# A change to a kernel

A Trainium2 kernel in Tile for eight cores. Each change is traced through the code before it is run; then its result is given, and at the end why.

## The inputs

From the reference program:

~~~python
kernel_name = 'mk_decoder_preln_d1_seqx_r8_e9bd60'
~~~

The reference program's inputs, by name, type and shape, before any split over the cores:

~~~text
x: bfloat16 [16, 56, 512]
ctx_4096: bfloat16 [16, 1500, 512]
L0_attn_wq: bfloat16 [512, 512]
L0_attn_wk: bfloat16 [512, 128]
L0_attn_wv: bfloat16 [512, 128]
L0_attn_wo: bfloat16 [512, 512]
L0_xattn_Wq_d: bfloat16 [512, 64]
L0_xattn_W_qk: bfloat16 [64, 512]
L0_xattn_Wkv_d: bfloat16 [512, 32]
L0_xattn_Wv_u: bfloat16 [32, 512]
L0_ffn_gate: bfloat16 [8, 16]
L0_ffn_kernel: bfloat16 [512, 512]
L0_ffn_bias: bfloat16 [512]
L0_ffn_lora_A: bfloat16 [16, 32, 512]
L0_ffn_lora_B: bfloat16 [16, 512, 32]
L0_ffn_lora_A_shared: bfloat16 [32, 512]
L0_ffn_lora_B_shared: bfloat16 [512, 32]
~~~

## The kernel

This version passes the check below. Lines that stand in the diff are not repeated here, as marked.

~~~python
import concourse.bass as bass
import concourse.tile as tile
from concourse import mybir
from concourse.masks import make_identity
BF = mybir.dt.bfloat16
F32 = mybir.dt.float32
AF = mybir.ActivationFunctionType
OP = mybir.AluOpType
AX = mybir.AxisListType
CORES = ("core_a", "core_b", "hbm")
S = 56
D = 512
NK = 1500
NP = 125
NT = 12
EPS = 1e-5
def input_shard_spec():
    return {
        "x": (CORES, None, None),
        "ctx_4096": (CORES, None, None),
        "L0_ffn_gate": (CORES, None),
    }
def bc(ap, n):
    return ap.unsqueeze(1).to_broadcast([ap.shape[0], n, *ap.shape[1:]])
def kernel(tc, ins, outs):
    nc = tc.nc
    x, ctx = ins["x"], ins["ctx_4096"]
    out = outs[0]
    wq, wk, wv, wo = (ins["L0_attn_w" + c] for c in "qkvo")
    wqd, wqk = ins["L0_xattn_Wq_d"], ins["L0_xattn_W_qk"]
    wkvd, wvu = ins["L0_xattn_Wkv_d"], ins["L0_xattn_Wv_u"]
    gate, kern, bias = ins["L0_ffn_gate"], ins["L0_ffn_kernel"], ins["L0_ffn_bias"]
    la, lb = ins["L0_ffn_lora_A"], ins["L0_ffn_lora_B"]
    las, lbs = ins["L0_ffn_lora_A_shared"], ins["L0_ffn_lora_B_shared"]
    with (
        tc.sbuf_pool(name="w", bufs=1) as W,
        tc.sbuf_pool(name="a", bufs=1) as A,
        tc.sbuf_pool(name="r", bufs=3) as R,
        tc.psum_pool(name="ps", bufs=2) as P,
# ... lines 40 to 97 stand in the diff
            nc.gpsimd.affine_select(
                out=mneg[64 * b : 64 * b + 64],
                in_=mneg[64 * b : 64 * b + 64],
                compare_op=OP.is_ge,
                fill=-1e30,
                base=0,
# ... lines 104 to 153 stand in the diff
                    qkv[:, 0, rep * 128 : rep * 128 + 128],
                    wq_r[:, rep, k],
                    xnT[:, k],
# ... lines 157 to 189 stand in the diff
                            sp[64 * b : 64 * b + S, a2, e * 224 : e * 224 + 224],
                            kT[32 * a : 32 * a + 32, e, 64 * b : 64 * b + S],
                            qT[32 * a : 32 * a + 32, :, 64 * b : 64 * b + S],
                            start=False,
                            stop=True,
                            tile_position=(32 * a, 64 * b),
                            skip_group_check=True,
                        )
            nc.scalar.activation(
                pS[:, 4 * half : 4 * half + 4].rearrange("p (a e) r i -> p a (e r i)", e=2),
                sp[:, :, 0:448],
# ... lines 201 to 272 stand in the diff
                qx_p[:, m], wqk2[:, m].rearrange("k t j l -> k (t j l)"), cqT[:], start=True, stop=True
            )
# ... lines 275 to 287 stand in the diff
                        tp[:, t, k, 0:NP],
# ... lines 289 to 299 stand in the diff
                    nc.tensor.matmul(cn[:, t], cT[:, t, k], wkvd_s[:, k], start=k == 0, stop=k == 3)
            nc.vector.tensor_copy(
                ckv[b][:, 2 * p : 2 * p + 2],
                cn[:].unsqueeze(2).to_broadcast([128, 2, 2, 32]),
            )
            ct = P.tile([128, 128], BF, tag="tp")
            nc.tensor.transpose(
# ... lines 307 to 455 stand in the diff
~~~

## The check

Each version is built for the chip and then run in the instruction-level simulator with its race detector on. The run must end, and the outputs must be finite and agree with the reference within bounds. A version can fail by a data race, a semaphore race, a deadlock, NaN or inf, wrong values, a read of memory that it has not written, or a refusal by the build. The simulator fills memory that was never written with NaN and refuses most reads of bytes that still belong to an earlier tile. Tile gives a tile its slot at its first write; tiles of one tag take their slots in the order in which the code first writes them, while other ready work may be reordered; a deadlock over slots is found when the kernel is built.

## Change 1, to the kernel above

~~~diff
--- before.py
+++ after.py
@@ -40,58 +40,43 @@
         tc.psum_pool(name="pq", bufs=1) as Q,
     ):
         xt = A.tile([128, D], BF, name="xt")
-        nc.sync.dma_start(xt[0:S], x[0])
+        nc.vector.memset(xt[96:128], 0.0)
+        xf = x.flatten_outer() if hasattr(x, "flatten_outer") else x.rearrange("b i d -> (b i) d")
+        nc.sync.dma_start(xt[0:64], xf[0:64])
         nc.scalar.dma_start(xt[64 : 64 + S], x[1])
-        nc.gpsimd.dma_start(xt[S:64], x[0, 0:8])
-        nc.gpsimd.dma_start(xt[64 + S : 128], x[0, 0:8])
         wq_s = W.tile([128, 4, D], BF, name="wq_s")
         wk_s = W.tile([128, 4, 128], BF, name="wk_s")
         wv_s = W.tile([128, 4, 128], BF, name="wv_s")
         wo_s = W.tile([128, 4, D], BF, name="wo_s")
+        nc.sync.dma_start(wk_s[:], wk.rearrange("(p k) n -> p k n", k=4))
         nc.sync.dma_start(wq_s[:], wq.rearrange("(p k) n -> p k n", k=4))
-        nc.sync.dma_start(wk_s[:], wk.rearrange("(p k) n -> p k n", k=4))
-        nc.sync.dma_start(wv_s[:], wv.rearrange("(p k) n -> p k n", k=4))
+        nc.scalar.dma_start(wv_s[:], wv.rearrange("(p k) n -> p k n", k=4))
+        nc.scalar.preload_act_table_set("natural_log_exp_and_others")
         wkvd_s = W.tile([128, 4, 32], BF, name="wkvd_s")
-        nc.gpsimd.dma_start(wkvd_s[:], wkvd.rearrange("(k p) n -> p k n", k=4))
+        nc.sync.dma_start(wkvd_s[:], wkvd.rearrange("(k p) n -> p k n", k=4))
         cx = [A.tile([128, NT, D], BF, name=f"cx{b}") for b in range(2)]
         def load_ctx(eng, b, t0, t1):
             eng.dma_start(
                 cx[b][:NP, t0:t1], ctx[b].rearrange("(p t) d -> p t d", t=NT)[:, t0:t1]
             )
         load_ctx(nc.sync, 0, 0, 4)
-        nc.sync.dma_start(wo_s[:], wo.rearrange("(p k) n -> p k n", k=4))
-        wqd_s = W.tile([128, 4, 64], BF, name="wqd_s")
-        nc.gpsimd.dma_start(wqd_s[:], wqd.rearrange("(k p) n -> p k n", k=4))
-        wqk_s = W.tile([64, D], BF, name="wqk_s")
-        nc.gpsimd.dma_start(wqk_s[:], wqk[:, :])
         load_ctx(nc.sync, 0, 4, 8)
+        nc.sync.dma_start(wo_s[:], wo.rearrange("(k p) n -> p k n", k=4))
         load_ctx(nc.sync, 0, 8, 12)
         load_ctx(nc.sync, 1, 0, 6)
         load_ctx(nc.sync, 1, 6, 12)
         kern_s = W.tile([128, 4, D], BF, name="kern_s")
-        nc.sync.dma_start(kern_s[:], kern.rearrange("(k p) n -> p k n", k=4))
         la_s = W.tile([128, 4, D], BF, name="la_s")
         nc.sync.dma_start(la_s[:], la.rearrange("(k n) r i -> (n r) k i", k=4))
         lb_s = W.tile([128, 64, 32], BF, name="lb_s")
         nc.sync.dma_start(lb_s[:], lb.rearrange("n (a b) r -> (n a) b r", a=8))
-        aa = W.tile([64, D], BF, name="aa")
-        nc.gpsimd.dma_start(aa[32:64], las[:, :])
-        bs_s = W.tile([128, 4, 32], BF, name="bs_s")
-        nc.gpsimd.dma_start(bs_s[:], lbs.rearrange("(k p) r -> p k r", k=4))
-        wvu_s = W.tile([128, D], BF, name="wvu_s")
-        for c in range(4):
-            nc.gpsimd.dma_start(wvu_s[32 * c : 32 * c + 32], wvu[:, :])
-        bias_s = W.tile([128, D], BF, name="bias_s")
-        nc.gpsimd.dma_start(bias_s[:], bias[:].unsqueeze(0).to_broadcast([128, D]))
-        g4 = W.tile([4, 4], BF, name="g4")
-        nc.gpsimd.dma_start(g4[:], gate[:, :].rearrange("o (k n) -> (o n) k", n=4))
-        g16 = W.tile([16, 1], BF, name="g16")
-        nc.gpsimd.dma_start(g16[:], gate[:, :].rearrange("o n -> n o"))
-        nc.scalar.preload_act_table_set("natural_log_exp_and_others")
+        nc.sync.dma_start(kern_s[:], kern.rearrange("(k p) n -> p k n", k=4))
         ident = W.tile([128, 128], BF, name="ident")
         make_identity(nc, ident[:])
         eps_t = W.tile([128, 1], F32, name="eps_t")
         nc.vector.memset(eps_t[:], EPS)
+        warm = W.tile([128, D], BF, name="warm")
+        nc.vector.memset(warm[:], 0.0)
         mneg = W.tile([128, S], BF, name="mneg")
         nc.gpsimd.memset(mneg[:], 0.0)
         for b in range(2):
@@ -104,50 +89,78 @@
                 pattern=[[1, S]],
                 channel_multiplier=-1,
             )
+        va = A.tile([128, 8, 17], BF, name="va")
+        nc.gpsimd.memset(va[:], 1.0)
+        zer = W.tile([128, 16, 17], BF, name="zer")
+        nc.gpsimd.memset(zer[:], 0.0)
         par = W.tile([128, 2], F32, name="par")
-        nc.gpsimd.memset(par[:], 0.0)
         par4 = W.tile([128, 4, 2, 16], BF, name="par4")
         nc.vector.tensor_copy(
             par4[:], ident[:].rearrange("p (a e d) -> p a e d", a=4, e=2)
         )
         nc.vector.tensor_reduce(par[:, 0:1], par4[:, :, 0, :], AX.XY, OP.add)
         nc.vector.tensor_reduce(par[:, 1:2], par4[:, :, 1, :], AX.XY, OP.add)
-        identf = W.tile([128, 128], F32, name="identf")
-        nc.vector.tensor_copy(identf[:], ident[:])
-        ones_f = W.tile([128, 64], F32, name="ones_f")
-        nc.vector.memset(ones_f[:], 1.0)
         ones32 = W.tile([128, 32], BF, name="ones32")
-        nc.vector.memset(ones32[:], 1.0)
-        zer = W.tile([128, 272], BF, name="zer")
-        nc.gpsimd.memset(zer[:], 0.0)
+        nc.gpsimd.memset(ones32[:], 1.0)
         cmean = W.tile([128, 128], BF, name="cmean")
         nc.gpsimd.memset(cmean[:], 1.0 / D)
+        cTs = [A.tile([128, 2, 4, 128], BF, name=f"cT{i}") for i in range(3)]
+        for cT in cTs:
+            nc.gpsimd.memset(cT[:, :, :, NP:128], 0.0)
+        wqd_s = W.tile([128, 4, 64], BF, name="wqd_s")
+        nc.gpsimd.dma_start(wqd_s[:], wqd.rearrange("(k p) n -> p k n", k=4))
+        wqk_s = W.tile([64, D], BF, name="wqk_s")
+        nc.gpsimd.dma_start(wqk_s[:], wqk[:, :])
+        g4 = W.tile([4, 4], BF, name="g4")
+        nc.gpsimd.dma_start(g4[:], gate[:, :].rearrange("o (k n) -> (o n) k", n=4))
+        g16 = W.tile([16, 1], BF, name="g16")
+        nc.gpsimd.dma_start(g16[:], gate[:, :].rearrange("o n -> n o"))
+        las_s = W.tile([128, D], BF, name="las_s")
+        nc.gpsimd.memset(las_s[32:128], 0.0)
+        nc.gpsimd.dma_start(las_s[0:32], las[:, :])
+        bsT = W.tile([128, D], BF, name="bsT")
+        nc.gpsimd.memset(bsT[:], 0.0)
+        bs_s = W.tile([128, 4, 32], BF, name="bs_s")
+        nc.gpsimd.dma_start(bs_s[:], lbs.rearrange("(k p) r -> p k r", k=4))
+        wvu_s = W.tile([128, D], BF, name="wvu_s")
+        for c in range(4):
+            nc.gpsimd.dma_start(wvu_s[32 * c : 32 * c + 32], wvu[:, :])
+        bias_s = W.tile([128, D], BF, name="bias_s")
+        nc.gpsimd.dma_start(bias_s[:], bias[:].unsqueeze(0).to_broadcast([128, D]))
+        wm = Q.tile([128, D], F32, tag="tx")
+        for _ in range(9):
+            nc.tensor.matmul(wm[:], warm[:, 0:128], warm[:], start=True, stop=True)
         def stats(src, tag):
+            n = src.shape[0]
             st = R.tile([128, 6], F32, tag="st")
-            nc.vector.bn_stats(st[:], src)
+            nc.vector.bn_stats(st[:n], src)
             mv = R.tile([128, 2], F32, tag="mv")
-            nc.vector.bn_aggr(mv[:], st[:])
+            nc.vector.bn_aggr(mv[:n], st[:n])
             lnv = R.tile([128, 1], F32, tag="lnv")
-            nc.scalar.activation(lnv[:], mv[:, 1:2], AF.Ln, bias=eps_t[:])
+            nc.scalar.activation(lnv[:n], mv[:n, 1:2], AF.Ln, bias=eps_t[:n])
             rs = A.tile([128, 1], F32, name="rs" + tag)
-            nc.scalar.activation(rs[:], lnv[:], AF.Exp, scale=-0.5)
+            nc.scalar.activation(rs[:n], lnv[:n], AF.Exp, scale=-0.5)
             return mv, rs
         mv1, r1 = stats(xt[:], "1")
         xn = A.tile([128, D], BF, name="xn")
         nc.vector.tensor_scalar(xn[:], xt[:], mv1[:, 0:1], r1[:], OP.subtract, OP.mult)
-        xnT_p = Q.tile([128, 4, 128], BF, tag="po")
+        xnT_p = Q.tile([128, 4, 128], BF, tag="pp")
         xnv = xn[:].rearrange("r (p k) -> r k p", k=4)
         for k in range(4):
             nc.tensor.transpose(xnT_p[:, k], xnv[:, k], ident[:])
         xnT = A.tile([128, 4, 128], BF, name="xnT")
         nc.vector.tensor_copy(xnT[:], xnT_p[:])
         wq_r = W.tile([128, 4, 4, 128], BF, name="wq_r")
-        for rep, eng in enumerate((nc.gpsimd.tensor_copy, nc.scalar.copy, nc.scalar.copy, nc.vector.tensor_copy)):
+        for rep, eng in enumerate((nc.scalar.copy, nc.vector.tensor_copy, nc.vector.tensor_copy, nc.gpsimd.tensor_copy)):
             eng(
                 wq_r[:, rep].rearrange("p k (g d) -> p k g d", d=16),
                 wq_s[:].rearrange("p k (g r d) -> p r k g d", r=4, d=16)[:, rep],
             )
         qkv = P.tile([128, 2, 512], F32, tag="sc")
+        for k in range(4):
+            nc.tensor.matmul(qkv[:, 1, 0:128], wk_s[:, k], xnT[:, k], start=k == 0, stop=k == 3)
+        for k in range(4):
+            nc.tensor.matmul(qkv[:, 1, 128:256], xnT[:, k], wv_s[:, k], start=k == 0, stop=k == 3)
         for rep in range(4):
             for k in range(4):
                 nc.tensor.matmul(
@@ -157,33 +170,29 @@
                     start=k == 0,
                     stop=k == 3,
                 )
-        for k in range(4):
-            nc.tensor.matmul(qkv[:, 1, 0:128], wk_s[:, k], xnT[:, k], start=k == 0, stop=k == 3)
-        for k in range(4):
-            nc.tensor.matmul(qkv[:, 1, 128:256], xnT[:, k], wv_s[:, k], start=k == 0, stop=k == 3)
-        qT = A.tile([128, 4, 128], BF, name="qT")
-        nc.scalar.copy(qT[:], qkv[:, 0].rearrange("p (r i) -> p r i", r=4))
         kT = A.tile([128, 2, 128], BF, name="kT")
         for e in range(2):
             nc.vector.tensor_scalar(kT[:, e], qkv[:, 1, 0:128], par[:, e : e + 1], None, OP.mult)
-        va = A.tile([128, 8, 17], BF, name="va")
-        nc.gpsimd.memset(va[:], 1.0)
         nc.vector.tensor_copy(
             va[:, :, 0:16], qkv[:, 1, 128:256].rearrange("p (g d) -> p g d", d=16)
         )
-        oa = Q.tile([128, 16, 17], F32, tag="po")
-        ob = Q.tile([128, 16, 17], F32, tag="pd")
-        oab = [oa, ob]
-        for o in oab:
-            nc.tensor.matmul(o[:], ident[:], zer[:].rearrange("p (h d) -> p h d", d=17), start=True, stop=True)
+        qT = A.tile([128, 4, 128], BF, name="qT")
+        qp = qkv[:, 0].rearrange("p (r i) -> p r i", r=4)
+        nc.scalar.copy(qT[:, 0:2], qp[:, 0:2])
+        nc.vector.tensor_copy(qT[:, 2:4], qp[:, 2:4])
         pS = A.tile([128, 8, 4, S], BF, name="pS")
-        for half in range(2):
+        at = A.tile([128, 32, 16], BF, name="at")
+        aT = A.tile([128, 4, 128], BF, name="aT")
+        x1_p = Q.tile([128, D], F32, tag="pp")
+        nc.tensor.matmul(x1_p[:], ident[:], xt[:], start=True, stop=False)
+        def scores(half):
             sp = P.tile([128, 2, 512], F32, tag="sc")
             for a2 in range(2):
+                nc.tensor.matmul(
+                    sp[:, a2, 0:448], ident[:], bc(mneg[:], 8), start=True, stop=True
+                )
+            for a2 in range(2):
                 a = 2 * half + a2
-                nc.tensor.matmul(
-                    sp[:, a2, 0:448], ident[:], bc(mneg[:], 8), start=True, stop=True
-                )
                 for e in range(2):
                     for b in range(2):
                         nc.tensor.matmul(
@@ -201,72 +210,73 @@
                 AF.Exp,
                 scale=0.25,
             )
-        for g in range(8):
-            for rep in range(4):
-                for b in range(2):
-                    nc.tensor.matmul(
-                        oab[g // 4][64 * b : 64 * b + S, (g % 4) * 4 + rep],
-                        pS[64 * b : 64 * b + S, g, rep],
-                        va[64 * b : 64 * b + S, g],
-                        start=False,
-                        stop=True,
-                        tile_position=(64 * b, 64 * b),
-                        skip_group_check=True,
-                    )
-        den_s = A.tile([128, 32], F32, name="den_s")
-        rec = A.tile([128, 32], F32, name="rec")
-        at = A.tile([128, 32, 16], BF, name="at")
-        for h in range(2):
-            nc.vector.tensor_scalar(
-                den_s[:, 16 * h : 16 * h + 16], oab[h][:, :, 16], 1e-30, None, OP.max
-            )
-            nc.vector.reciprocal(rec[:, 16 * h : 16 * h + 16], den_s[:, 16 * h : 16 * h + 16])
+        def values(half, o):
+            nc.tensor.matmul(o, ident[:], zer[:], start=True, stop=True)
+            for g in range(4 * half, 4 * half + 4):
+                for rep in range(4):
+                    for b in range(2):
+                        nc.tensor.matmul(
+                            o[64 * b : 64 * b + S, (g % 4) * 4 + rep],
+                            pS[64 * b : 64 * b + S, g, rep],
+                            va[64 * b : 64 * b + S, g],
+                            start=False,
+                            stop=True,
+                            tile_position=(64 * b, 64 * b),
+                            skip_group_check=True,
+                        )
+            den = R.tile([128, 16], F32, tag="den")
+            nc.vector.tensor_scalar(den[:], o[:, :, 16], 1e-30, None, OP.max)
+            rec = R.tile([128, 16], F32, tag="rec")
+            nc.vector.reciprocal(rec[:], den[:])
             nc.vector.tensor_tensor(
-                at[:, 16 * h : 16 * h + 16],
-                oab[h][:, :, 0:16],
-                rec[:, 16 * h : 16 * h + 16].unsqueeze(2).to_broadcast([128, 16, 16]),
+                at[:, 16 * half : 16 * half + 16],
+                o[:, :, 0:16],
+                rec[:].unsqueeze(2).to_broadcast([128, 16, 16]),
                 OP.mult,
             )
-        aT_p = P.tile([128, 4, 128], BF, tag="tp")
-        atv = at[:].rearrange("r h d -> r (h d)").rearrange("r (p k) -> r k p", k=4)
-        for k in range(4):
-            nc.tensor.transpose(aT_p[:, k], atv[:, k], ident[:])
-        aT = A.tile([128, 4, 128], BF, name="aT")
-        nc.vector.tensor_copy(aT[:], aT_p[:])
-        x1_p = Q.tile([128, D], F32, tag="po")
-        nc.tensor.matmul(x1_p[:], ident[:], xt[:], start=True, stop=False)
-        for k in range(4):
-            nc.tensor.matmul(x1_p[:], aT[:, k], wo_s[:, k], start=False, stop=k == 3)
-        x1h = A.tile([128, D], BF, name="x1h")
-        nc.scalar.copy(x1h[:], x1_p[:])
-        mv2, r2 = stats(x1_p[:], "2")
-        x1l = A.tile([128, D], BF, name="x1l")
-        nc.vector.tensor_tensor(x1l[:], x1_p[:], x1h[:], OP.subtract)
-        x1T_p = Q.tile([128, 4, 128], BF, tag="pd")
-        for k in range(4):
-            nc.tensor.transpose(x1T_p[:, k], x1h[:, k * 128 : k * 128 + 128], ident[:])
-        x1T = A.tile([128, 4, 128], BF, name="x1T")
-        nc.scalar.copy(x1T[:], x1T_p[:])
-        wm_p = P.tile([128, 64], F32, tag="tp")
+            aT_p = Q.tile([128, 2, 128], BF, tag="tx")
+            for k in range(2):
+                nc.tensor.transpose(
+                    aT_p[:, k],
+                    at[:, 16 * half + 8 * k : 16 * half + 8 * k + 8].rearrange("r h d -> r (h d)"),
+                    ident[:],
+                )
+            nc.vector.tensor_copy(aT[:, 2 * half : 2 * half + 2], aT_p[:])
+            for k in range(2 * half, 2 * half + 2):
+                nc.tensor.matmul(x1_p[:], aT[:, k], wo_s[:, k], start=False, stop=k == 3)
+        scores(0)
+        scores(1)
+        o01 = P.tile([128, 2, 512], F32, tag="sc")
+        for half in range(2):
+            values(half, o01[:, half, 0:272].rearrange("p (h d) -> p h d", d=17))
+        wm_p = Q.tile([128, 64], F32, tag="tx")
         for k in range(4):
             nc.tensor.matmul(wm_p[:], cmean[:], wqd_s[:, k], start=k == 0, stop=k == 3)
         wqdc = W.tile([128, 4, 64], BF, name="wqdc")
         nc.vector.tensor_tensor(wqdc[:], wqd_s[:], bc(wm_p[:], 4), OP.subtract)
-        diag = A.tile([128, 128], F32, name="diag")
-        nc.vector.tensor_scalar(diag[:], identf[:], r2[:], None, OP.mult)
-        cr = P.tile([128, 2, 512], F32, tag="sc")
-        nc.tensor.matmul(cr[0:64, 1, 0:128], ones_f[:], diag[:], start=True, stop=True)
-        for k in range(4):
-            nc.tensor.matmul(cr[0:64, 0, 0:128], wqdc[:, k], x1T[:, k], start=k == 0, stop=k == 3)
-        cq0 = A.tile([64, 128], F32, name="cq0")
-        nc.scalar.copy(cq0[:], cr[0:64, 0, 0:128])
-        cqT = A.tile([64, 128], BF, name="cqT")
-        nc.vector.tensor_tensor(cqT[:], cq0[:], cr[0:64, 1, 0:128], OP.mult)
         wqk2 = W.tile([64, 8, 2, 2, 32], BF, name="wqk2")
         for t in range(2):
             nc.gpsimd.tensor_copy(
                 wqk2[:, :, t], wqk_s[:].rearrange("k (j m l) -> k m j l", j=2, m=8)
             )
+        x1h = A.tile([128, D], BF, name="x1h")
+        nc.scalar.copy(x1h[:, 0:256], x1_p[:, 0:256])
+        nc.scalar.copy(x1h[:, 256:512], x1_p[:, 256:512])
+        mv2, r2 = stats(x1_p[:], "2")
+        x1T_p = Q.tile([128, 4, 128], BF, tag="tx")
+        for k in range(4):
+            nc.tensor.transpose(x1T_p[:, k], x1h[:, k * 128 : k * 128 + 128], ident[:])
+        x1T = A.tile([128, 4, 128], BF, name="x1T")
+        nc.vector.tensor_copy(x1T[:], x1T_p[:])
+        cr = P.tile([128, 2, 512], F32, tag="sc")
+        for k in range(4):
+            nc.tensor.matmul(cr[:, 0, 0:64], x1T[:, k], wqdc[:, k], start=k == 0, stop=k == 3)
+        cqn = A.tile([128, 64], BF, name="cqn")
+        nc.vector.tensor_scalar(cqn[:], cr[:, 0, 0:64], r2[:], None, OP.mult)
+        cqT_p = Q.tile([64, 128], BF, tag="tx")
+        nc.tensor.transpose(cqT_p[:], cqn[:], ident[:])
+        cqT = A.tile([64, 128], BF, name="cqT")
+        nc.vector.tensor_copy(cqT[:], cqT_p[:])
         qx_p = P.tile([128, 8, 128], F32, tag="sc")
         for m in range(8):
             nc.tensor.matmul(
@@ -275,13 +285,13 @@
         qx = A.tile([128, 8, 128], BF, name="qx")
         nc.vector.tensor_copy(qx[:, 0:4], qx_p[:, 0:4])
         nc.scalar.copy(qx[:, 4:8], qx_p[:, 4:8])
+        x1l = A.tile([128, D], BF, name="x1l")
+        nc.vector.tensor_tensor(x1l[:], x1_p[:], x1h[:], OP.subtract)
         ckv = [A.tile([128, NT, 2, 32], BF, name=f"ckv{b}") for b in range(2)]
         ckvT = [A.tile([128, NT // 2, 128], BF, name=f"ckvT{b}") for b in range(2)]
-        cTs = [A.tile([128, 2, 4, 128], BF, name=f"cT{i}") for i in range(3)]
-        for cT in cTs:
-            nc.gpsimd.memset(cT[:, :, :, NP:128], 0.0)
         def ctx_pair(b, p):
             tp = P.tile([128, 2, 4, 128], BF, tag="tp")
+            cT = cTs[(6 * b + p) % 3]
             for t in range(2):
                 for k in range(4):
                     nc.tensor.transpose(
@@ -289,11 +299,7 @@
                         cx[b][:NP, 2 * p + t, k * 128 : k * 128 + 128],
                         ident[:NP, :NP],
                     )
-            cT = cTs[(6 * b + p) % 3]
-            if b == 0 and p % 2:
-                nc.scalar.copy(cT[:, :, :, 0:NP], tp[:, :, :, 0:NP])
-            else:
-                nc.vector.tensor_copy(cT[:, :, :, 0:NP], tp[:, :, :, 0:NP])
+            nc.vector.tensor_copy(cT[:, :, :, 0:NP], tp[:, :, :, 0:NP])
             cn = P.tile([128, 2, 32], F32, tag="tp")
             for t in range(2):
                 for k in range(4):
@@ -307,149 +313,202 @@
                 ct[:], ckv[b][:, 2 * p : 2 * p + 2].rearrange("p t j l -> p (t j l)"), ident[:]
             )
             nc.vector.tensor_copy(ckvT[b][:, p], ct[:])
-        for b in range(2):
-            for p in range(6):
-                ctx_pair(b, p)
         oT = A.tile([128, 4, 128], BF, name="oT")
-        nc.gpsimd.memset(oT[:], 0.0)
-        for b in range(2):
-            po = Q.tile([128, 4, S], F32, tag="po")
-            pd = Q.tile([128, 4, S], F32, tag="pd")
-            for t in range(NT):
-                sp = P.tile([128, 2, 512], F32, tag="sc")
-                for j in range(2):
-                    r0 = 64 * (t % 2) + 32 * j
-                    nc.tensor.matmul(
-                        sp[:NP, j, 0:448],
-                        ckvT[b][r0 : r0 + 32, t // 2, 0:NP],
-                        qx[r0 : r0 + 32, :, 64 * b : 64 * b + S],
-                        start=True,
-                        stop=True,
-                        tile_position=(r0, 0),
-                    )
-                pT = R.tile([128, 16, S], BF, tag="pT", bufs=8)
-                nc.scalar.activation(
-                    pT[:NP].rearrange("p (j m) i -> p j (m i)", j=2),
-                    sp[:NP, :, 0:448],
-                    AF.Exp,
-                    scale=float(32**-0.5),
-                )
-                pTv = pT[:NP].rearrange("p (h c) i -> p c h i", c=4)
+        pps = {}
+        pTs = {}
+        def unit_scores(b, t):
+            sp = P.tile([128, 2, 512], F32, tag="sc")
+            for j in range(2):
+                r0 = 64 * (t % 2) + 32 * j
+                nc.tensor.matmul(
+                    sp[:NP, j, 0:448],
+                    ckvT[b][r0 : r0 + 32, t // 2, 0:NP],
+                    qx[r0 : r0 + 32, :, 64 * b : 64 * b + S],
+                    start=True,
+                    stop=True,
+                    tile_position=(r0, 0),
+                )
+            pT = R.tile([128, 16, S], BF, tag="pT", bufs=10)
+            pTs[b, t] = pT
+            nc.scalar.activation(
+                pT[:NP].rearrange("p (j m) i -> p j (m i)", j=2),
+                sp[:NP, :, 0:448],
+                AF.Exp,
+                scale=float(32**-0.5),
+            )
+        def unit_values(b, t):
+            if t == 0:
+                pp_b = Q.tile([128, 2, 4, S], F32, tag="pp")
+                pps[b] = pp_b
+                nc.tensor.matmul(
+                    pps[b][:], ident[:], warm[:, 0:448].rearrange("p (a h i) -> p a h i", a=2, h=4),
+                    start=True, stop=True,
+                )
+            pT = pTs.pop((b, t))
+            pTv = pT[:NP].rearrange("p (h c) i -> p c h i", c=4)
+            for v in range(2):
                 for c in range(4):
                     nc.tensor.matmul(
-                        po[32 * c : 32 * c + 32],
-                        ckv[b][:NP, t, 0],
+                        pps[b][32 * c : 32 * c + 32, v],
+                        (ckv[b][:NP, t, 0], ones32[:NP])[v],
                         pTv[:, c],
-                        start=t == 0,
-                        stop=t == NT - 1,
+                        start=False,
+                        stop=True,
                         tile_position=(0, 32 * c),
                         skip_group_check=True,
                     )
-                for c in range(4):
-                    nc.tensor.matmul(
-                        pd[32 * c : 32 * c + 32],
-                        ones32[:NP],
-                        pTv[:, c],
-                        start=t == 0,
-                        stop=t == NT - 1,
-                        tile_position=(0, 32 * c),
-                        skip_group_check=True,
-                    )
+        F = {}
+        def ffn_gates():
+            e4 = W.tile([4, 4, 32], BF, name="e4")
+            nc.vector.tensor_copy(e4[:], ident[0:4, 0:4].unsqueeze(2).to_broadcast([4, 4, 32]))
+            e16 = W.tile([16, 16, 8], BF, name="e16")
+            nc.vector.tensor_copy(e16[:], ident[0:16, 0:16].unsqueeze(2).to_broadcast([16, 16, 8]))
+            gg_p = Q.tile([128, 5], F32, tag="tx")
+            nc.tensor.matmul(gg_p[:, 0:4], e4[:].rearrange("n m r -> n (m r)"), g4[:], start=True, stop=True)
+            nc.tensor.matmul(gg_p[:, 4:5], e16[:].rearrange("n m r -> n (m r)"), g16[:], start=True, stop=True)
+            gg = W.tile([128, 5], F32, name="gg")
+            nc.vector.tensor_copy(gg[:], gg_p[:])
+            rsel = W.tile([128, 32], BF, name="rsel")
+            nc.vector.tensor_reduce(
+                rsel[:], ident[:].rearrange("p (n r) -> p r n", n=4), AX.X, OP.max
+            )
+            gAm = W.tile([128, 4, 4, 32], BF, name="gAm")
+            for k in range(4):
+                nc.vector.tensor_scalar(gAm[:, k], bc(rsel[:], 4), gg[:, k : k + 1], None, OP.mult)
+            gBm = W.tile([128, 8], BF, name="gBm")
+            nc.vector.tensor_reduce(
+                gBm[:], ident[:].rearrange("p (n a) -> p a n", n=16), AX.X, OP.max
+            )
+            nc.vector.tensor_tensor(gBm[:], gBm[:], gg[:, 4:5].to_broadcast([128, 8]), OP.mult)
+            wvb = W.tile([128, 4, 128], BF, name="wvb")
+            nc.gpsimd.memset(wvb[:], 0.0)
+            for c in range(4):
+                nc.gpsimd.tensor_copy(
+                    wvb[32 * c : 32 * c + 32, :, 32 * c : 32 * c + 32],
+                    wvu_s[32 * c : 32 * c + 32].rearrange("l (h c d) -> l h c d", c=4, d=32)[:, :, c],
+                )
+            F.update(gAm=gAm, gBm=gBm, wvb=wvb)
+        def ffn_ab():
+            ae_p = Q.tile([128, D], F32, tag="tx")
+            for k in range(4):
+                nc.tensor.matmul(
+                    ae_p[:], F["gAm"][:, k].rearrange("p q r -> p (q r)"), la_s[:, k], start=k == 0, stop=k == 3
+                )
+            aa = W.tile([128, D], BF, name="aa")
+            nc.vector.tensor_copy(aa[:], ae_p[:])
+            be_p = P.tile([128, 16, 8], F32, tag="tp")
+            for s in range(16):
+                nc.tensor.matmul(
+                    be_p[:, s], lb_s[:, 4 * s : 4 * s + 4].rearrange("p q r -> p (q r)"), F["gBm"][:],
+                    start=True, stop=True,
+                )
+            bes = W.tile([128, 8, 16], BF, name="bes")
+            nc.vector.tensor_copy(bes[:].rearrange("p a s -> p s a"), be_p[:])
+            qsel = W.tile([128, 4], BF, name="qsel")
+            nc.vector.tensor_reduce(qsel[:], ident[:].rearrange("p (q r) -> p q r", q=4), AX.X, OP.max)
+            bb = W.tile([128, 8, 16, 4], BF, name="bb")
+            nc.vector.tensor_tensor(
+                bb[:],
+                bes[:].unsqueeze(3).to_broadcast([128, 8, 16, 4]),
+                qsel[:].unsqueeze(1).unsqueeze(1).to_broadcast([128, 8, 16, 4]),
+                OP.mult,
+            )
+            bsT_p = Q.tile([32, 4, 128], BF, tag="tx")
+            for k in range(4):
+                nc.tensor.transpose(bsT_p[:, k], bs_s[:, k], ident[:])
+            nc.vector.tensor_copy(bsT[0:32], bsT_p[:].rearrange("r k p -> r (k p)"))
+            F.update(aa=aa, bb=bb, bsT=bsT)
+        wf = W.tile([128, 4, D], BF, name="wf")
+        wc = W.tile([128, 4, D], BF, name="wc")
+        wvc = W.tile([128, 4, D], BF, name="wvc")
+        def ffn_we(k):
+            we_p = P.tile([128, D], F32, tag="tp")
+            nc.tensor.matmul(
+                we_p[:], las_s[:, k * 128 : k * 128 + 128], F["bsT"][:], start=True, stop=False,
+            )
+            nc.tensor.matmul(
+                we_p[:], F["aa"][:, k * 128 : k * 128 + 128], F["bb"][:].rearrange("p a s q -> p (a s q)"),
+                start=False, stop=True,
+            )
+            nc.vector.tensor_tensor(wf[:, k], we_p[:], kern_s[:, k], OP.add)
+        def ffn_centre():
+            cm_p = Q.tile([128, D], F32, tag="tx")
+            for k in range(4):
+                nc.tensor.matmul(cm_p[:], cmean[:], wf[:, k], start=k == 0, stop=k == 3)
+            cm = W.tile([128, D], F32, name="cm")
+            nc.vector.tensor_copy(cm[:], cm_p[:])
+            for k in range(4):
+                (nc.gpsimd if k == 3 else nc.vector).tensor_tensor(wc[:, k], wf[:, k], cm[:], OP.subtract)
+            wvT_p = P.tile([128, 4, 128], BF, tag="tp")
+            for k in range(4):
+                nc.tensor.transpose(wvT_p[:, k], F["wvb"][:, k], ident[:])
+            wvT = W.tile([128, 4, 128], BF, name="wvT")
+            nc.vector.tensor_copy(wvT[:], wvT_p[:])
+            F.update(wvT=wvT)
+        def ffn_wvc(k):
+            wv_p = P.tile([128, D], F32, tag="tp")
+            nc.tensor.matmul(wv_p[:], F["wvT"][:, k], wc[:, k], start=True, stop=True)
+            nc.vector.tensor_copy(wvc[:, k], wv_p[:])
+        res = [A.tile([S, D], BF, name=f"res{b}") for b in range(2)]
+        def tail(b):
+            c0 = 64 * b
             rd = R.tile([128, 4, S], F32, tag="rd")
-            nc.vector.reciprocal(rd[:], pd[:])
-            nc.vector.tensor_tensor(oT[:, :, 64 * b : 64 * b + S], po[:], rd[:], OP.mult)
-        e4 = W.tile([4, 4, 32], BF, name="e4")
-        nc.vector.tensor_copy(e4[:], ident[0:4, 0:4].unsqueeze(2).to_broadcast([4, 4, 32]))
-        e16 = W.tile([16, 16, 8], BF, name="e16")
-        nc.vector.tensor_copy(e16[:], ident[0:16, 0:16].unsqueeze(2).to_broadcast([16, 16, 8]))
-        gg_p = P.tile([128, 5], F32, tag="tp")
-        nc.tensor.matmul(gg_p[:, 0:4], e4[:].rearrange("n m r -> n (m r)"), g4[:], start=True, stop=True)
-        nc.tensor.matmul(gg_p[:, 4:5], e16[:].rearrange("n m r -> n (m r)"), g16[:], start=True, stop=True)
-        gg = W.tile([128, 5], F32, name="gg")
-        nc.vector.tensor_copy(gg[:], gg_p[:])
-        gAm = W.tile([128, 4, 32], BF, name="gAm")
-        rsel = W.tile([128, 32], BF, name="rsel")
-        nc.vector.tensor_reduce(
-            rsel[:], ident[:].rearrange("p (n r) -> p r n", n=4), AX.X, OP.max
-        )
-        nc.vector.tensor_tensor(
-            gAm[:], bc(rsel[:], 4), gg[:, 0:4].unsqueeze(2).to_broadcast([128, 4, 32]), OP.mult
-        )
-        gBm = W.tile([128, 8], BF, name="gBm")
-        nc.vector.tensor_reduce(
-            gBm[:], ident[:].rearrange("p (n a) -> p a n", n=16), AX.X, OP.max
-        )
-        nc.vector.tensor_tensor(gBm[:], gBm[:], gg[:, 4:5].to_broadcast([128, 8]), OP.mult)
-        ae_p = P.tile([128, D], F32, tag="tp")
-        for k in range(4):
-            nc.tensor.matmul(ae_p[0:32], gAm[:, k], la_s[:, k], start=k == 0, stop=k == 3)
-        nc.vector.tensor_copy(aa[0:32], ae_p[0:32])
-        be_p = P.tile([128, 64, 8], F32, tag="tp")
-        for o in range(64):
-            nc.tensor.matmul(be_p[0:32, o], lb_s[:, o], gBm[:], start=True, stop=True)
-        bb = W.tile([64, D], BF, name="bb")
-        nc.vector.tensor_copy(
-            bb[0:32].rearrange("r (a o) -> r o a", a=8), be_p[0:32]
-        )
-        bsT_p = P.tile([128, 4, 128], BF, tag="tp")
-        for k in range(4):
-            nc.tensor.transpose(bsT_p[32:64, k], bs_s[:, k], ident[:])
-        nc.vector.tensor_copy(bb[32:64].rearrange("r (k p) -> r k p", k=4), bsT_p[32:64])
-        wf = W.tile([128, 4, D], BF, name="wf")
-        for k in range(4):
-            we_p = P.tile([128, D], F32, tag="tp")
-            nc.tensor.matmul(we_p[:], aa[:, k * 128 : k * 128 + 128], bb[:], start=True, stop=True)
-            nc.vector.tensor_tensor(wf[:, k], we_p[:], kern_s[:, k], OP.add)
-        cm_p = P.tile([128, D], F32, tag="tp")
-        for k in range(4):
-            nc.tensor.matmul(cm_p[:], cmean[:], wf[:, k], start=k == 0, stop=k == 3)
-        cm = W.tile([128, D], F32, name="cm")
-        nc.vector.tensor_copy(cm[:], cm_p[:])
-        wc = W.tile([128, 4, D], BF, name="wc")
-        for k in range(4):
-            nc.vector.tensor_tensor(wc[:, k], wf[:, k], cm[:], OP.subtract)
-        wvb = W.tile([128, 4, 128], BF, name="wvb")
-        nc.gpsimd.memset(wvb[:], 0.0)
-        for c in range(4):
-            nc.vector.tensor_copy(
-                wvb[32 * c : 32 * c + 32, :, 32 * c : 32 * c + 32],
-                wvu_s[32 * c : 32 * c + 32].rearrange("l (h c d) -> l h c d", c=4, d=32)[:, :, c],
-            )
-        wvT_p = P.tile([128, 4, 128], BF, tag="tp")
-        for k in range(4):
-            nc.tensor.transpose(wvT_p[:, k], wvb[:, k], ident[:])
-        wvT = W.tile([128, 4, 128], BF, name="wvT")
-        nc.vector.tensor_copy(wvT[:], wvT_p[:])
-        wvc = W.tile([128, 4, D], BF, name="wvc")
-        for k in range(4):
-            wv_p = P.tile([128, D], F32, tag="tp")
-            nc.tensor.matmul(wv_p[:], wvT[:, k], wc[:, k], start=True, stop=True)
-            nc.vector.tensor_copy(wvc[:, k], wv_p[:])
-        x2_p = P.tile([128, D], F32, tag="tp")
-        y_p = P.tile([128, D], F32, tag="tp")
-        nc.tensor.matmul(x2_p[:], ident[:], x1h[:], start=True, stop=False)
-        nc.tensor.matmul(x2_p[:], ident[:], x1l[:], start=False, stop=True)
-        for k in range(4):
-            nc.tensor.matmul(y_p[:], x1T[:, k], wc[:, k], start=k == 0, stop=False)
-        for k in range(4):
-            nc.tensor.matmul(
-                x2_p[:, k * 128 : k * 128 + 128], oT[:, k], wvb[:, k], start=False, stop=k == 3,
-                skip_group_check=True,
-            )
-        for k in range(4):
-            nc.tensor.matmul(y_p[:], oT[:, k], wvc[:, k], start=False, stop=k == 3)
-        mv3, r3 = stats(x2_p[:], "3")
-        xb = A.tile([128, D], F32, name="xb")
-        nc.vector.tensor_tensor(xb[:], x2_p[:], bias_s[:], OP.add)
-        res = A.tile([128, D], BF, name="res")
-        nc.vector.scalar_tensor_tensor(res[:], y_p[:], r3[:], xb[:], OP.mult, OP.add)
-        every = A.tile([128, 8, D], BF, name="every")
-        with tc.collective(replica_groups=[list(range(8))], shared_outs=[every[:]], sems=1) as cc:
-            (recv,) = cc.sems
-            n = cc.remote_dma_broadcast_einops(
-                every[:], res[:], remote_sem=recv, repeat="R p f -> S p R f"
-            )
-            cc.wait_inc(recv, n, acquire=[every[:]])
+            if b == 0:
+                nc.vector.reciprocal(rd[:], pps[b][:, 1])
+            else:
+                ld = R.tile([128, 4, S], F32, tag="ld")
+                nc.scalar.activation(ld[:], pps[b][:, 1], AF.Ln)
+                nc.scalar.activation(rd[:], ld[:], AF.Exp, scale=-1.0)
+            nc.vector.tensor_tensor(oT[:, :, c0 : c0 + S], pps[b][:, 0], rd[:], OP.mult)
+            x2_p = P.tile([S, D], F32, tag="tp")
+            y_p = P.tile([S, D], F32, tag="tp")
+            nc.tensor.matmul(x2_p[:], ident[:, c0 : c0 + S], x1h[:], start=True, stop=False)
+            nc.tensor.matmul(x2_p[:], ident[:, c0 : c0 + S], x1l[:], start=False, stop=True)
+            for k in range(4):
+                nc.tensor.matmul(y_p[:], x1T[:, k, c0 : c0 + S], wc[:, k], start=k == 0, stop=False)
+            for k in range(4):
+                nc.tensor.matmul(
+                    x2_p[:, k * 128 : k * 128 + 128], oT[:, k, c0 : c0 + S], F["wvb"][:, k],
+                    start=False, stop=True, skip_group_check=True,
+                )
+            for k in range(4):
+                nc.tensor.matmul(y_p[:], oT[:, k, c0 : c0 + S], wvc[:, k], start=False, stop=k == 3)
+            mv3, r3 = stats(x2_p[:], f"3{b}")
+            xb = R.tile([S, D], F32, tag="xb")
+            nc.vector.tensor_tensor(xb[:], x2_p[:], bias_s[:S], OP.add)
+            nc.vector.scalar_tensor_tensor(res[b][:], y_p[:], r3[:S], xb[:], OP.mult, OP.add)
+        every = [A.tile([S, 8, D], BF, name=f"every{b}") for b in range(2)]
         ov = out.rearrange("(r b) i d -> b i r d", b=2)
-        nc.sync.dma_start(ov[0], every[0:S])
-        nc.scalar.dma_start(ov[1], every[64 : 64 + S])
+        work = []
+        for p in range(6):
+            work.append(lambda p=p: ctx_pair(1, p))
+        work += [ffn_gates, ffn_ab]
+        for k in range(4):
+            work.append(lambda k=k: ffn_we(k))
+        work.append(ffn_centre)
+        for k in range(4):
+            work.append(lambda k=k: ffn_wvc(k))
+        for p in range(6):
+            ctx_pair(0, p)
+        with tc.collective(replica_groups=[list(range(8))], shared_outs=[every[0][:], every[1][:]], sems=2) as cc:
+            def gather(b):
+                n = cc.remote_dma_broadcast_einops(
+                    every[b][:], res[b][:], remote_sem=cc.sems[b], repeat="R p f -> S p R f"
+                )
+                cc.wait_inc(cc.sems[b], n, acquire=[every[b][:]])
+            units = [(b, t) for b in range(2) for t in range(NT)]
+            unit_scores(*units[0])
+            unit_scores(*units[1])
+            for u, (b, t) in enumerate(units):
+                unit_values(b, t)
+                if u + 2 < len(units):
+                    unit_scores(*units[u + 2])
+                if work:
+                    work.pop(0)()
+                if (b, t) == (1, 6):
+                    tail(0)
+                    gather(0)
+                    nc.sync.dma_start(ov[0], every[0][:])
+            tail(1)
+            gather(1)
+            nc.sync.dma_start(ov[1], every[1][:])
~~~

### Trace

1. Hunks in order.
- Loads: `xt` gets a memset on 96:128 and `xf[0:64]`; queues change; `wo_s` becomes `(k p)`; `aa` leaves this place.
- Constants: `warm`, `va`, `zer` [128,16,17], `cTs`, `las_s`, `bsT` move or appear; `par` loses its memset; `wm` (tag `tx`) warms TensorE; `stats` takes n rows.
- Projections: `xnT_p` in `pp`; k and v precede q; `x1_p` opens in `pp`; masks precede scores.
- Attention: `values(half, o)` uses the two banks of `o01` (tag `sc`), `aT_p` in `tx`.
- Cross query: `cr`, `cqn` and `cqT_p` replace the diagonal form; `x1l` moves.
- Units: `pps[b]` in `pp` (bufs 1), `pT` with 10 buffers, a `work` list, `tail(b)`, and a collective with two semaphores around the units.

2. `xt` rows. `xf[0:64]` is 56 rows of x[0] and 8 of x[1]; `x[1]` fills 64:120; `nc.vector.memset(xt[96:128], 0.0)` leaves 120:128 zero. Is 96:120 raced? Both writes go to one tile, and Tile orders WAW by access history, so the DMA lands second. Every row is written; a zero row has variance 0 and `eps_t` keeps Ln finite. The hasattr test selects either form of a flattening; the attribute's presence is not printed.

3. PSUM total. `sc`: [128,2,512] F32 is 2 banks, times 2 is 4. `tp`: 2048 B at most, times 2 is 2. `tx` 1, `pp` 1. Total 8 of 8. `qx_p` is 8·128·4 = 4096 B, 2 banks; `pps` is 448·4 = 1792 B, one bank. It fits.

4. Head order. `at` slot 16·half+(g%4)·4+rep equals 4g+rep. `aT[:, k]` takes heads 8k..8k+7, that is columns 128k..128k+127. `wo` as `(k p) n` puts row 128k+p there. Do the old `(p k)` and the new form agree with their own transposes? Both do; `wq` and `xnv` keep `(p k)` together.

5. Accumulation in `x1_p`. `start=True, stop=False` on ident·xt, then four matmuls with `start=False`, in bank `pp`; other `start=True` matmuls between them land in `sc` or `tx`. The Trainium skill states that the flag clears one bank only, so bits survive. `o01[:, half, 0:272]`: each half has its own bank, first covered by `zer` with `start=True`, setting 272 columns in all quadrants. The later adds are sound. Rows 56:64 hold zeros; max 1e-30 keeps the reciprocal finite.

6. Scores. Both masks are written before the tiled matmuls; bank `a2` then sees one row tile `32 * a`, and b=0 and b=1 use different partition halves. No two different row tiles share a bank × quadrant among the tiled scores. In `values`, rows 0 and 64 go with columns 0 and 64: different quadrants of one bank.

7. Cross query. `cr[:, 0, 0:64]` is x1T.T·wqdc over 128 rows, scaled per row by `r2`, transposed to [64,128]. `x1_p` stays until `x1l` is written from it; then `pp` is free for `pps[0]`. `tx` goes `wm`, `aT_p`, `aT_p`, `wm_p`, `x1T_p`, `cqT_p`, `gg_p`, `ae_p`, `bsT_p`, `cm_p`, each read before the next is written. `wm` has no reader; its release follows its matmuls.

8. `pps` over slots. `pps[1]` is first written at u=12, yet `pps[0]` is read by `tail(0)` at u=18, with one slot. Is that a cycle? The u=12 zero matmul waits for the release of `pps[0]`, which needs the reciprocal of `pps[0][:, 1]` and the multiply into `oT`. Those need `rd` (3 buffers, unused), `oT` columns 0:56, and unit values (0,0)–(0,11). None needs `pps[1]`. They are VectorE instructions, ready while the TensorE instructions wait, and other ready work may be reordered ahead. Meanwhile blocked values hold at most 10 `pT` tiles, which neither read needs. No cycle.

9. `work`: 6+2+4+1+4 = 17 items, popped at u=0..16. ctx pairs for b=1 run at u=0..5; `unit_scores(1,0)` is traced at u=10. `F["wvb"]`, `wc`, `wvc` are filled by u=16, before `tail(0)` at u=18. `pT` trips: two scores ahead, popped by key; first (0,0), middle (1,0), last (1,11). Each has its writer.

10. Unit values. The zero matmul sets 448 columns; then v=0 adds 224 columns with `ckv`, v=1 with `ones32`, at partitions 32c. K is 125 rows from row 0. Only TensorE writes. The denominator is a sum of exponentials, positive, so Ln and Exp(-ln) in `tail(1)` are finite.

11. FFN algebra. `gAm` replicates the gated selector four times, so `aa[(q r), i]` repeats per q. `be_p[(q r), s, a]` sums lb at output a·64+4s+q. `bb` keeps only q equal to the partition's own q, and column a·64+4s+q matches. `las_s` rows 32:128 and `bsT` rows 32:128 are zero, so the shared product uses 32 rows. Correct and written.

12. Operand legality. `nc.gpsimd.memset(las_s[32:128], 0.0)` covers 96 partitions from partition 32. Could the build refuse this span? The Trainium skill does not say which spans a start of 32 permits. This remains an open risk. GpSimd touches SBUF only: `wvb`, `wc[:, 3]` with `cm` in SBUF. VectorE multiplies have at most one PSUM input each. Reductions into BF16 are max; `par` is F32.

13. Tail. `ident[:, c0:c0+S]` selects 56 rows; `x2_p` and `y_p` take the two `tp` slots after earlier ones are released. `oT` outside the 56 columns is unwritten, and every read uses `c0 : c0 + S`. `stats` slices `[:n]`, and `r3[:S]` is what was written. Nothing stale is read.

14. Collective. `res[b]` is [56,512], `every[b]` [56,8,512]. Each gather has its own `cc.sems[b]`, so increments of one cannot meet the other's wait; `acquire=[every[b][:]]` stands before each output DMA. `ov[0]` is [56,8,512]. The body now holds compute; no X-bar transpose is in it, so the hang with remote writes does not apply.

15. SBUF growth: 8 KiB for the second `every`, 1 KiB for `res`, two `pT` of 1792 B, a few tiles of 1 to 4 KiB. Large tiles such as `cx` (24 KiB in all) leave the sum far below 208 KiB.

16. Weighing. The riskiest new access is the write of `pps[1]` into the only `pp` slot; `nc.vector.tensor_tensor(oT[:, :, c0 : c0 + S], pps[b][:, 0], rd[:], OP.mult)` frees it without needing `pps[1]`. The 96-partition memset is the remaining build risk, unsupported either way. The forecast is a pass.

Verdict before the run: it passes the check (chance of passing: 68 in 100).

### Result

The version was refused by the build.

~~~text
AssertionError: Memset output 0 (las_s_181) accesses 96 partitions starting at partition 32; an SBUF/PSUM operand of a non-DMA instruction must start at partition 0 (up to 128 partitions), 64 (up to 64) or 32 or 96 (up to 32)
~~~

## Trying a fix

Step 12 names this fault as its open risk: `nc.gpsimd.memset(las_s[32:128], 0.0)` starts at 32, where the message permits 32 partitions, and covers 96. The zeroing must start at 0, as for `bsT`, before the load into rows 0:32. No other printed operand breaks the rule.

~~~diff
--- before.py
+++ after.py
@@ -117,5 +117,5 @@
         nc.gpsimd.dma_start(g16[:], gate[:, :].rearrange("o n -> n o"))
         las_s = W.tile([128, D], BF, name="las_s")
-        nc.gpsimd.memset(las_s[32:128], 0.0)
+        nc.gpsimd.memset(las_s[:], 0.0)
         nc.gpsimd.dma_start(las_s[0:32], las[:, :])
         bsT = W.tile([128, D], BF, name="bsT")
~~~

The memset now covers 128 partitions from partition 0, a permitted span. It overlaps the DMA into `las_s[0:32]`, but Tile orders the two writes of one tile, so rows 0:32 keep the loaded data and rows 32:128 stay zero. No slot or byte is added. The refusal came before any scheduling, so the one-slot turnover of `pps` and the two-gather collective remain untested; they are the main risk, yet a pass is likelier. Chance of passing: 77 in 100.

The patched version passed the check.

The run confirms that the 96-partition span was the only fault the check met; the patched version was not run on a chip. The patch cures the fault for the check. It gives up one small overlap: the DMA into `las_s[0:32]` now waits for a memset that also covers those rows, where clearing `las_s[32:64]` and `las_s[64:128]` separately would leave it free. The message permits both of those spans, so the zeroing need not start at 0, as the try says it must. No other place needs mending.

## Why change 1 failed

The deciding rule ties the permitted span of a non-DMA operand to its start partition, and it comes from the build's message. In the kernel before the change the line did not exist: the same weights went into `aa[32:64]` by `nc.gpsimd.dma_start`, and the rule does not bind the operand of that plain DMA.

On a chip. The build refuses this version, so no program exists and nothing reaches a chip.

The trace in hindsight. Step 12 reached the deciding line and asked whether the build could refuse it, but left the question open, and step 16 forecast a pass over that unresolved risk. The printed code held a hint though no proof: the also new `nc.vector.memset(xt[96:128], 0.0)` stays within 32 partitions of its start, and `bsT`, which likewise holds data in rows 0 to 31 only, is cleared whole. The rule itself had to be known.

Steps 2, 6 and 8 hold. The patched version passed with the two writes of rows 96 to 119 of `xt`, with one row tile per bank in the scores, and with `pps[1]` taking the single `pp` slot, so no slot deadlock stood there.

To carry over. When a change adds a compute instruction on a partition slice, check start and length as a pair: per the build's message, up to 128 from partition 0, up to 64 from 64, but only up to 32 from 32 or 96, and no other start. A slice such as `[32:128]` fails while a whole-tile clear followed by the DMA passes.
